# A change to a kernel

A Trainium2 kernel in Tile for eight cores. Each change is traced through the code before it is run; then its result is given, and at the end why.

## The inputs

The reference program's inputs, by name, type and shape, before any split over the cores:

~~~text
x: bfloat16 [16, 128, 512]
ctx_512: bfloat16 [16, 128, 128]
L0_ffn_gate_weight: bfloat16 [32, 512]
L0_ffn_e_bias: bfloat16 [32]
L0_ffn_w1: bfloat16 [32, 256, 512]
L0_ffn_w2: bfloat16 [32, 512, 256]
L0_ffn_w3: bfloat16 [32, 256, 512]
L0_ffn_shared_w1: bfloat16 [256, 512]
L0_ffn_shared_w2: bfloat16 [512, 256]
L0_ffn_shared_w3: bfloat16 [256, 512]
~~~

## The kernel

This version passes the check below. Parts that the changes do not touch are left out, as marked.

~~~python
import concourse.bass as bass
from concourse import mybir
FH = mybir.dt.float16
BF = mybir.dt.bfloat16
F32 = mybir.dt.float32
I32 = mybir.dt.int32
ALU = mybir.AluOpType
ACT = mybir.ActivationFunctionType
AX = mybir.AxisListType
CORES = ("core_a", "core_b", "hbm")
GROUPS = [list(range(8))]
D = 512
NE = 4
NT = 4
NF = 5
NS = NT * 128
NTOK = 2048
NPAD = NTOK + 128 * NF
EPS = 1e-5
def input_shard_spec():
    return {
        "x": (CORES, None, None),
        "ctx_512": (CORES, None, None),
        "L0_ffn_w1": (CORES, None, None),
        "L0_ffn_w2": (CORES, None, None),
        "L0_ffn_w3": (CORES, None, None),
    }
def kernel(tc, ins, outs):
# ... lines 29 to 31 left out
    xg = nc.dram_tensor("xg", [NPAD, D], BF)
    part = nc.dram_tensor("part", [NPAD, D], BF)
# ... lines 34 to 38 left out
    ):
        def ps_s(shape, name, dt=F32):
            return ps.tile(shape, dt, name=name, tag="s", bufs=2)
        def ps_tp(shape, name, dt=BF):
            return ps.tile(shape, dt, name=name, tag="tp", bufs=2)
        def ps_av(shape, name, dt=F32):
            return ps.tile(shape, dt, name=name, tag="av", bufs=2)
        xs = cst.tile([128, 2, D], BF, name="xs")
        cx = cst.tile([128, 2, 128], BF, name="cx")
# ... lines 48 to 50 left out
        gwn = cst.tile([32, D], BF, name="gwn")
        nc.scalar.dma_start(out=gwn[:], in_=ins["L0_ffn_gate_weight"][:, :])
        ebb = cst.tile([128, 32], BF, name="ebb")
        nc.scalar.dma_start(out=ebb[:], in_=ins["L0_ffn_e_bias"][:].unsqueeze(0).to_broadcast([128, 32]))
        NW = NE + 1
        natw = wts.tile([128, 3 * NW, 1024], BF, name="natw")
# ... lines 57 to 67 left out
        ident = cst.tile([128, 128], BF, name="ident")
        nc.vector.memset(ident[:], 1.0)
        nc.gpsimd.affine_select(ident[:], ident[:], pattern=[[-1, 128]], compare_op=ALU.is_equal, fill=0.0, base=0, channel_multiplier=1)
        mhalf = cst.tile([128, 2], F32, name="mhalf")
        nc.gpsimd.memset(mhalf[:], -0.5)
        cm = cst.tile([128, 2, 2, 8, 2, 2, 16], BF, name="cm")
        vx = cst.tile([128, 2, 8, 17], BF, name="vx")
        nc.vector.memzero(cm[:, 0])
        nc.vector.memzero(cm[:, 1])
        nc.vector.memset(vx[:, :, :, 16:17], 1.0)
        def copy_keys(b):
            for j in range(2):
                nc.gpsimd.tensor_copy(cm[:, b, j, :, :, j, :], cx[:, b, :].rearrange("p (k d) -> p k d", k=8).unsqueeze(2).to_broadcast([128, 8, 2, 16]))
        h1 = cst.tile([128, 2, D], F32, name="h1")
        q = cst.tile([128, 2, D], BF, name="q")
        qT = cst.tile([128, 2, 4, 128], BF, name="qT")
        kbd = cst.tile([128, 2, 4, 2, 128], BF, name="kbd")
        def stats(src, tag):
            st = wk.tile([128, 6], F32, name=tag + "st")
            nc.vector.bn_stats(st[:], src)
            mv = wk.tile([128, 2], F32, name=tag + "mv")
            nc.vector.bn_aggr(mv[:], st[:])
            ve = wk.tile([128, 1], F32, name=tag + "ve")
            nc.vector.tensor_scalar(out=ve[:], in0=mv[:, 1:2], scalar1=EPS, scalar2=None, op0=ALU.add)
            r = wk.tile([128, 1], F32, name=tag + "r")
            nc.gpsimd.tensor_tensor(r[:], ve[:], mhalf[:, 0:1], ALU.pow)
            return mv, r
        wT = wts.tile([128, NW, 3, 1024], BF, name="wT")
        w1T = [wT[:, e, 0].rearrange("p (c i) -> p c i", c=4) for e in range(NW)]
        w3T = [wT[:, e, 1].rearrange("p (c i) -> p c i", c=4) for e in range(NW)]
        w2T = [wT[:, e, 2].rearrange("p (k d) -> p k d", k=2) for e in range(NW)]
        def w_unit(e, i, eng):
            tile, cols = (ps_tp([128, 1024], "wtp"), 0) if eng == "v" else (ps_s([128, 1024], "wts", BF), 0)
            tp = tile[:]
# ... lines 102 to 111 left out
        wunits = [(e, i) for e in [NE, 0, 1, 2, 3] for i in range(3)]
        def scores(b, cc, gp):
            sp = ps_s([128, 2, 2, 2, 128], "sp")
            for c2 in range(2):
                for j in range(2):
                    for gi in range(2):
                        rows = slice(64 * gp + 32 * gi, 64 * gp + 32 * gi + 32)
                        nc.tensor.matmul(sp[:, gi, c2, j, :], lhsT=kbd[rows, b, 2 * cc + c2, j, :], rhs=qT[rows, b, 2 * cc + c2, :], start=True, stop=True)
            p = wk.tile([128, 2, 2, 2, 128], BF, name=f"pT{cc}{gp}")
            nc.scalar.activation(p[:], sp[:], ACT.Exp)
            return p
        def keysT(b):
            ktp = ps_tp([128, 4, 2, 128], "ktp")
            for c in range(4):
                for j in range(2):
                    nc.tensor.transpose(ktp[:, c, j, :], cm[:, b, j, 2 * c:2 * c + 2].rearrange("p k r j d -> p (k r j d)"), ident[:])
            nc.vector.tensor_copy(kbd[:, b, 0:2], ktp[:, 0:2])
            nc.scalar.activation(kbd[:, b, 2:4], ktp[:, 2:4], ACT.Copy)
        def queriesT(b):
            qtp = ps_tp([128, 4, 128], "qtp")
            for c in range(4):
                nc.tensor.transpose(qtp[:, c, :], q[:, b, 128 * c:128 * c + 128], ident[:])
            nc.vector.tensor_copy(qT[:, b], qtp[:])
        def make_q(b, mv, r):
            rq = wk.tile([128, 1], F32, name="rq")
            nc.vector.tensor_scalar(out=rq[:], in0=r[:], scalar1=0.25, scalar2=None, op0=ALU.mult)
            nc.vector.tensor_scalar(out=q[:, b, :], in0=xs[:, b, :], scalar1=mv[:, 0:1], scalar2=rq[:], op0=ALU.subtract, op1=ALU.mult)
        def normalise(b, pT, v=None, bs=None):
            if v is None:
                v, bs = vx[:, b], slice(b, b + 1)
            for hf in range(2):
                av = ps_av([128, 16, 17], "av")
                for hh in range(16):
                    h = 16 * hf + hh
                    c, g, j = h // 8, (h % 8) // 2, h % 2
                    nc.tensor.matmul(av[:, hh, :], lhsT=pT[c // 2][g // 2][:, g % 2, c % 2, j, :], rhs=v[:, h // 4, :], start=True, stop=True)
                rc = wk.tile([128, 16], F32, name="rc")
                nc.vector.reciprocal(rc[:], av[:, :, 16])
                at = wk.tile([128, 1, 256], F32, name="at")
                nc.vector.tensor_tensor(at[:, 0].rearrange("p (h d) -> p h d", d=16), av[:, :, 0:16], rc[:].unsqueeze(2).to_broadcast([128, 16, 16]), ALU.mult)
                cols = slice(256 * hf, 256 * hf + 256)
                nc.vector.tensor_tensor(h1[:, bs, cols], at[:], xs[:, bs, cols], ALU.add)
        ET = mybir.EngineType
        def take(n, eng):
            for _ in range(n):
                w_unit(*wunits.pop(0), eng)
        sel32 = cst.tile([128, 32], BF, name="sel32")
        eye2 = cst.tile([2, 2], F32, name="eye2")
        mx = cst.tile([128, 2], F32, name="mx")
        ksq = cst.tile([128, 2, 128], F32, name="ksq")
        qsq = [cst.tile([128, D], BF, name=f"qsq{b}") for b in range(2)]
        qn = cst.tile([128, 64], F32, name="qn")
        kn = cst.tile([128, 16], F32, name="kn")
        mxb = cst.tile([128, 2], BF, name="mxb")
        mr2 = cst.tile([2, 1], F32, name="mr2")
        mqs = cst.tile([1, 2], F32, name="mqs")
        safe = cst.tile([1, 1], F32, name="safe")
        unsafe = cst.tile([1, 1], I32, name="unsafe")
        zw = cst.tile([128, D], BF, name="zw")
        nc.vector.memset(zw[:], 0.0)
        def warm(n, dm):
            for _ in range(n):
                nc.tensor.matmul(dm[:], lhsT=zw[:, 0:128], rhs=zw[:], start=True, stop=True)
        with tc.manual_schedule(engines={ET.PE, ET.Activation, ET.DVE, ET.Pool}):
            dm = ps_av([128, D], "dm")
            warm(5, dm)
            copy_keys(0)
            s0 = stats(xs[:, 0, :], "l1")
            s1 = stats(xs[:, 1, :], "l1")
            copy_keys(1)
            for b in range(2):
                nc.gpsimd.tensor_copy(vx[:, b, :, 0:16], cx[:, b, :].rearrange("p (k d) -> p k d", k=8))
            keysT(0)
            warm(2, dm)
            make_q(0, *s0)
            queriesT(0)
            make_q(1, *s1)
            pA = {}
            pA[0, 0, 0] = scores(0, 0, 0)
            pA[0, 0, 1] = scores(0, 0, 1)
            keysT(1)
            queriesT(1)
            nc.gpsimd.tensor_tensor(ksq[:], cx[:], cx[:], ALU.mult)
            for b in range(2):
                nc.gpsimd.tensor_tensor(qsq[b][:], q[:, b], q[:, b], ALU.mult)
            nc.gpsimd.tensor_copy(eye2[:], ident[0:2, 0:2])
            pA[0, 1, 0] = scores(0, 1, 0)
            take(1, "v")
            nc.vector.tensor_reduce(kn[:], ksq[:].rearrange("p b (k d) -> p (b k) d", d=16), axis=AX.X, op=ALU.add)
            nc.vector.tensor_reduce(mx[:, 1:2], kn[:], axis=AX.X, op=ALU.max)
            pA[0, 1, 1] = scores(0, 1, 1)
            take(1, "v")
            gtp = ps_tp([128, 4, 32], "gtp")
            for c in range(4):
                nc.tensor.transpose(gtp[:, c, :], gwn[:, 128 * c:128 * c + 128], ident[0:32, 0:32])
            gwT = cst.tile([128, 4, 32], BF, name="gwT")
            nc.vector.tensor_copy(gwT[:], gtp[:])
            pA[1, 0, 0] = scores(1, 0, 0)
            take(1, "v")
            nc.vector.tensor_reduce(qn[:, 0:32], qsq[0][:].rearrange("p (h d) -> p h d", d=16), axis=AX.X, op=ALU.add)
            normalise(0, [[pA[0, c, g] for g in range(2)] for c in range(2)])
            pA[1, 0, 1] = scores(1, 0, 1)
            take(1, "v")
            nc.vector.tensor_reduce(qn[:, 32:64], qsq[1][:].rearrange("p (h d) -> p h d", d=16), axis=AX.X, op=ALU.add)
            nc.vector.tensor_reduce(mx[:, 0:1], qn[:], axis=AX.X, op=ALU.max)
            nc.vector.tensor_scalar(out=mxb[:], in0=mx[:], scalar1=1.02, scalar2=None, op0=ALU.mult)
            pA[1, 1, 0] = scores(1, 1, 0)
            take(1, "v")
            mp = ps_tp([2, 128], "mp")
            nc.tensor.transpose(mp[:], mxb[:], ident[:])
            nc.vector.tensor_reduce(mr2[:], mp[:], axis=AX.X, op=ALU.max)
            pA[1, 1, 1] = scores(1, 1, 1)
            take(1, "v")
            mq = ps_tp([1, 2], "mq", F32)
            nc.tensor.matmul(mq[:], lhsT=mr2[:], rhs=eye2[:], start=True, stop=True)
            nc.vector.tensor_copy(mqs[:], mq[:])
            nc.vector.tensor_scalar(out=safe[:], in0=mqs[:, 0:1], scalar1=mqs[:, 1:2], scalar2=3600.0, op0=ALU.mult, op1=ALU.is_le)
            nc.vector.tensor_scalar(out=unsafe[:], in0=safe[:], scalar1=-1.0, scalar2=1.0, op0=ALU.mult, op1=ALU.add)
            take(1, "v")
            with nc.allow_low_precision(reason="0/1 values"):
                nc.vector.tensor_reduce(sel32[:], ident[:].rearrange("p (g h) -> p h g", g=4), axis=AX.X, op=ALU.add)
            normalise(1, [[pA[1, c, g] for g in range(2)] for c in range(2)])
        slow = nc.values_load(unsafe[0:1, 0:1], min_val=0, max_val=1)
        with tc.If(slow > 0):
            with tc.For_i(0, 2, 1) as bi:
                qTf = wk.tile([128, 4, 128], BF, name="qTf", bufs=1)
                kf = wk.tile([128, 4, 2, 128], BF, name="kf", bufs=1)
                vf = wk.tile([128, 8, 17], BF, name="vf", bufs=1)
# ... lines 240 to 242 left out
                m = wk.tile([128, 4, 4, 2], F32, name="m")
                for g in range(4):
                    sp = ps_s([128, 4, 2, 128], "sp")
                    for c in range(4):
                        nc.tensor.matmul(sp[:, c], lhsT=qTf[32 * g:32 * g + 32, c, :], rhs=kf[32 * g:32 * g + 32, c].rearrange("p j t -> p (j t)"), start=True, stop=True)
                    nc.vector.tensor_reduce(m[:, :, g, :], sp[:], axis=AX.X, op=ALU.max)
                mn = wk.tile([128, 4, 32], BF, name="mn")
                nc.vector.tensor_scalar(out=mn[:], in0=m[:].rearrange("p c g j -> p (c g j)").unsqueeze(1).to_broadcast([128, 4, 32]), scalar1=-1.0, scalar2=None, op0=ALU.mult)
                mtp = ps_tp([128, 128], "mtp")
                nc.tensor.transpose(mtp[:], mn[:].rearrange("p a h -> p (a h)"), ident[:])
                mT = wk.tile([128, 128], BF, name="mT")
                nc.vector.tensor_copy(mT[:], mtp[:])
                pT = [[None, None], [None, None]]
                for cc in range(2):
                    for gp in range(2):
                        sp = ps_s([128, 2, 2, 2, 128], "sp")
                        for gi in range(2):
                            g = 2 * gp + gi
                            rows = slice(32 * g, 32 * g + 32)
                            for c2 in range(2):
                                c = 2 * cc + c2
                                for j in range(2):
                                    h = 8 * c + 2 * g + j
                                    nc.tensor.matmul(sp[:, gi, c2, j, :], lhsT=kf[rows, c, j, :], rhs=qTf[rows, c, :], start=True, stop=False)
                                    nc.tensor.matmul(sp[:, gi, c2, j, :], lhsT=sel32[rows, h:h + 1].to_broadcast([32, 128]), rhs=mT[rows, :], start=False, stop=True)
                        p = wk.tile([128, 2, 2, 2, 128], BF, name=f"pT{cc}{gp}")
                        nc.scalar.activation(p[:], sp[:], ACT.Exp)
                        pT[cc][gp] = p
                normalise(None, pT, vf, bass.ds(bi, 1))
        xrow = [cst.tile([128, D], BF, name=f"xrow{b}") for b in range(2)]
        xnT = cst.tile([128, 4, 2, 128], BF, name="xnT")
        identh = cst.tile([128, 128], FH, name="identh")
        nc.gpsimd.tensor_copy(identh[:], ident[:])
        cT = cst.tile([32, 2, 128], FH, name="cT")
        cme = cst.tile([128, 64], FH, name="cme")
        xgv = xg[0:NTOK, :].rearrange("(r b p) f -> r b p f", r=8, b=2)
        partv = part[0:NTOK, :].rearrange("(r b p) f -> r b p f", r=8, b=2)
        iota_i = cst.tile([128, NS], I32, name="iota_i")
        nc.gpsimd.iota(iota_i[:], pattern=[[1, NS]], base=1, channel_multiplier=0)
        iota1 = cst.tile([128, NS], FH, name="iota1")
        nc.gpsimd.tensor_copy(iota1[:], iota_i[:])
        dump_i = cst.tile([128, NF], I32, name="dump_i")
        nc.gpsimd.iota(dump_i[:], pattern=[[128, NF]], base=NTOK, channel_multiplier=1)
        dump = cst.tile([128, NF], F32, name="dump")
        nc.gpsimd.tensor_copy(dump[:], dump_i[:])
        tri = cst.tile([128, 2, 128], F32, name="tri")
# ... lines 289 to 292 left out
        emask = cst.tile([128, 4], F32, name="emask")
# ... lines 294 to 296 left out
        amask = cst.tile([128, 2], F32, name="amask")
        nc.gpsimd.tensor_tensor(amask[:], emask[:, 0:2], emask[:, 2:4], ALU.add)
        bc_i = cst.tile([128, 4], I32, name="bc_i")
        nc.gpsimd.iota(bc_i[:], pattern=[[-2048, 4]], base=-8192, channel_multiplier=64)
        bc_f = cst.tile([128, 4], F32, name="bc_f")
        nc.gpsimd.tensor_copy(bc_f[:], bc_i[:])
        basec = cst.tile([128, 4], FH, name="basec")
        nc.gpsimd.tensor_tensor(basec[:], bc_f[:], emask[:], ALU.mult)
        tc_i = cst.tile([128, 2], I32, name="tc_i")
        nc.gpsimd.iota(tc_i[:], pattern=[[-64, 2]], base=0, channel_multiplier=1)
        half2 = cst.tile([128, 2], F32, name="half2")
# ... lines 308 to 310 left out
        ones2 = cst.tile([128, 2], FH, name="ones2")
        nc.gpsimd.tensor_copy(ones2[:], half2[:])
        tc_f = cst.tile([128, 2], F32, name="tc_f")
        nc.gpsimd.tensor_copy(tc_f[:], tc_i[:])
        tcol2 = cst.tile([128, 2], FH, name="tcol2")
        nc.gpsimd.tensor_tensor(tcol2[:], tc_f[:], half2[:], ALU.mult)
        basea = cst.tile([128, 1], FH, name="basea")
        own = cst.tile([128, 4], F32, name="own")
        nc.gpsimd.tensor_tensor(own[:], basec[:], emask[:], ALU.mult)
        for e in range(1, 4):
            nc.gpsimd.tensor_tensor(own[:, 0:1], own[:, 0:1], own[:, e:e + 1], ALU.add)
        nc.gpsimd.tensor_copy(basea[:], own[:, 0:1])
        NK = 12
        ci = cst.tile([128, NK], I32, name="ci")
        nc.gpsimd.iota(ci[:], pattern=[[128, NK]], base=NS, channel_multiplier=0)
        thr = cst.tile([128, NK], F32, name="thr")
        nc.gpsimd.tensor_copy(thr[:], ci[:])
        ci2 = cst.tile([128, NF], I32, name="ci2")
        nc.gpsimd.iota(ci2[:], pattern=[[1, NF]], base=0, channel_multiplier=0)
        fio = cst.tile([128, NF], F32, name="fio")
        nc.gpsimd.tensor_copy(fio[:], ci2[:])
        zeros64 = cst.tile([128, 64], F32, name="zeros64")
        nc.gpsimd.memset(zeros64[:], 0.0)
        zrow = cst.tile([128, 2, D], BF, name="zrow")
# ... lines 335 to 337 left out
        for k in range(NF):
            rs = slice(NTOK + 128 * k, NTOK + 128 * k + 128)
            nc.sync.dma_start(out=part[rs, :], in_=zrow[:, 0, :])
            nc.sync.dma_start(out=xg[rs, :], in_=zrow[:, 0, :])
        with (
            tc.collective(replica_groups=GROUPS, shared_outs=[cme[:], xg[0:NTOK, :]], sems=3) as cc,
            tc.manual_schedule(engines={ET.PE, ET.Activation, ET.DVE}),
        ):
            sems = cc.sems
            incs = [None] * 3
            dm = ps_av([128, D], "dm")
            warm(8, dm)
            sB = [stats(h1[:, b, :], "l2") for b in range(2)]
            xns, xlos, xtps = [], [], []
            for b in range(2):
                mv, r = sB[b]
                xn = wk.tile([128, D], F32, name="xn")
                mr_ = wk.tile([128, 1], F32, name="mr_")
                nc.vector.tensor_scalar(out=mr_[:], in0=mv[:, 0:1], scalar1=r[:], scalar2=-1.0, op0=ALU.mult, op1=ALU.mult)
                nc.vector.tensor_scalar(out=xrow[b][:], in0=h1[:, b, :], scalar1=r[:], scalar2=mr_[:], op0=ALU.mult, op1=ALU.add)
                nc.scalar.activation(xn[:], h1[:, b, :], ACT.Identity, bias=mr_[:], scale=r[:])
                incs[b] = cc.remote_dma_broadcast_einops(xgv[:, b], xrow[b][:], remote_sem=sems[b], repeat="R p f -> S R p f")
                xtp = ps_tp([128, 2, 4, 128], "xtp")
                for c in range(4):
                    nc.tensor.transpose(xtp[:, 0, c, :], xrow[b][:, 128 * c:128 * c + 128], ident[:])
                xlo = wk.tile([128, D], BF, name="xlo")
                nc.vector.tensor_tensor(xlo[:], xn[:], xrow[b][:], ALU.subtract)
                xtps.append(xtp)
                xlos.append(xlo)
                warm(1, dm)
            lg = ps_av([128, 2, 32], "lg")
            for b in range(2):
                for c in range(4):
                    nc.tensor.transpose(xtps[b][:, 1, c, :], xlos[b][:, 128 * c:128 * c + 128], ident[:])
                xloT = wk.tile([128, 4, 128], BF, name="xloT")
                nc.vector.tensor_copy(xnT[:, :, b, :], xtps[b][:, 0])
                nc.scalar.activation(xloT[:], xtps[b][:, 1], ACT.Copy)
                warm(1, dm)
                for c in range(4):
                    nc.tensor.matmul(lg[:, b, :], lhsT=xnT[:, c, b, :], rhs=gwT[:, c, :], start=(c == 0), stop=False)
                for c in range(4):
                    nc.tensor.matmul(lg[:, b, :], lhsT=xloT[:, c, :], rhs=gwT[:, c, :], start=False, stop=(c == 3))
            G2 = [128, 2, 8]
            en = wk.tile([128, 2, 32], F32, name="en")
            nc.scalar.activation(en[:], lg[:], ACT.Exp, scale=-1.0)
            for _ in range(4):
                take(1, "a")
                warm(2, dm)
            nc.vector.tensor_scalar(out=en[:], in0=en[:], scalar1=1.0, scalar2=None, op0=ALU.add)
            sc = wk.tile([128, 2, 32], F32, name="sc")
            nc.vector.reciprocal(sc[:], en[:])
            sf = wk.tile([128, 2, 8, 4], F32, name="sf")
            nc.vector.tensor_tensor(sf[:].rearrange("p b g k -> p b (g k)"), sc[:], ebb[:].unsqueeze(1).to_broadcast([128, 2, 32]), ALU.add)
            hi = wk.tile([128, 2, 8, 2], F32, name="hi")
            lo = wk.tile([128, 2, 8, 2], F32, name="lo")
            nc.vector.tensor_tensor(hi[:], sf[:, :, :, 0:2], sf[:, :, :, 2:4], ALU.max)
            nc.vector.tensor_tensor(lo[:], sf[:, :, :, 0:2], sf[:, :, :, 2:4], ALU.min)
            t1 = wk.tile(G2, F32, name="t1")
            t2 = wk.tile(G2, F32, name="t2")
            t3 = wk.tile(G2, F32, name="t3")
# ... lines 398 to 401 left out
            gs = wk.tile(G2, F32, name="gs")
            nc.vector.tensor_tensor(gs[:], t1[:], t2[:], ALU.add)
            v8 = wk.tile(G2, F32, name="v8")
# ... lines 405 to 407 left out
            gr = wk.tile(G2, F32, name="gr")
            for b in range(2):
                nc.vector.match_replace(gr[:, b], v8[:, b], gs[:, b], -3.0e38)
            ms = wk.tile([128, 2, 8, 4], F32, name="ms")
            nc.vector.scalar_tensor_tensor(out=ms[:].rearrange("p b g k -> p (b g) k"), in0=gr[:].rearrange("p b g -> p (b g)").unsqueeze(2).to_broadcast([128, 16, 4]), scalar=-2.9e38, in1=sf[:].rearrange("p b g k -> p (b g) k"), op0=ALU.is_lt, op1=ALU.mult)
            v8b = wk.tile(G2, F32, name="v8b")
            mr = wk.tile([128, 2, 32], F32, name="mr")
            cw = wk.tile([128, 2, 32], F32, name="cw")
            sw = wk.tile([128, 2], F32, name="sw")
# ... lines 417 to 424 left out
            cwn = wk.tile([128, 2, 32], FH, name="cwn")
            nc.vector.tensor_tensor(cwn[:], cw[:], sw[:].unsqueeze(2).to_broadcast([128, 2, 32]), ALU.mult)
            ctp = ps_tp([32, 2, 128], "ctp", FH)
            for b in range(2):
                nc.tensor.transpose(ctp[:, b], cwn[:, b], identh[:])
            nc.vector.tensor_copy(cT[:], ctp[:])
            take(len(wunits), "a")
            warm(3, dm)
            incs[2] = cc.remote_dma_broadcast_einops(cme[:], cT[:].rearrange("e b t -> e (b t)"), remote_sem=sems[2], rearrange="R (S e) (g t) -> S (e R g) t", sizes={"e": 4, "g": 4})
            cc.wait_inc(sems[2], incs[2], acquire=[cme[:]])
            for b in range(2):
                cc.wait_inc(sems[b], incs[b], acquire=[xgv[:, b]])
        BC = lambda t, shape: t.to_broadcast(shape)
        mk = cst.tile([128, 64], F32, name="mk")
        cs = cst.tile([128, 64], F32, name="cs")
        mka = cst.tile([128, 2, 64], F32, name="mka")
        am = amask[:].unsqueeze(2).to_broadcast([128, 2, 64])
        off = cst.tile([128, 2], F32, name="off")
        oA = cst.tile([128, NS], FH, name="oA")
        oB = cst.tile([128, NS], FH, name="oB")
        vbd = cst.tile([128, 2, 64], FH, name="vbd")
        wbd = cst.tile([128, 2, 64], FH, name="wbd")
        bp2 = cst.tile([128, NT, 4], F32, name="bp2")
        idx = cst.tile([128, NT, NE], I32, name="idx")
        wv = cst.tile([128, NT, NE], F32, name="wv")
        nb = cst.tile([128, NE], F32, name="nb")
        ohs = [cst.tile([128, NS], FH, name=f"oh{pr}") for pr in range(2)]
        nc.gpsimd.tensor_tensor(wbd[:], cme[:].unsqueeze(1).to_broadcast([128, 2, 64]), am, ALU.mult)
        with tc.manual_schedule(engines={ET.PE, ET.Activation, ET.DVE}):
            nc.vector.tensor_scalar(out=mk[:], in0=cme[:], scalar1=0.0, scalar2=None, op0=ALU.is_gt)
            nc.vector.tensor_tensor_scan(cs[:], mk[:], zeros64[:], 0.0, ALU.add, ALU.add)
            nc.vector.tensor_tensor(mka[:], mk[:].unsqueeze(1).to_broadcast([128, 2, 64]), am, ALU.mult)
            offp = ps_tp([128, 2], "offp", F32)
            for i in range(2):
                nc.tensor.matmul(offp[:, i:i + 1], lhsT=tri[:, i], rhs=cs[:, 63:64], start=True, stop=True)
            nc.vector.tensor_copy(off[:], offp[:, 0:2])
            nc.vector.scalar_tensor_tensor(out=vbd[:], in0=cs[:].unsqueeze(1).to_broadcast([128, 2, 64]), scalar=off[:, 0:1], in1=mka[:], op0=ALU.add, op1=ALU.mult)
            nc.vector.tensor_scalar(out=oA[:], in0=iota1[:], scalar1=off[:, 0:1], scalar2=None, op0=ALU.is_gt)
            nc.vector.tensor_scalar(out=oB[:], in0=iota1[:], scalar1=off[:, 1:2], scalar2=-1.0, op0=ALU.is_gt, op1=ALU.mult)
            bp = ps_av([128, NT, 4], "bp")
            gps = []
            for pr in range(2):
                rw = slice(64 * pr, 64 * pr + 64)
                gp = ps_s([128, 2, 512], "gp")
                gps.append(gp)
                for o, st in ((oA, True), (oB, False)):
                    nc.tensor.matmul(gp[:, 0, :], lhsT=vbd[rw].rearrange("p a t -> p (a t)"), rhs=o[rw], start=st, stop=not st)
            ips = []
            for pr in range(2):
                nc.vector.tensor_tensor(ohs[pr][:], gps[pr][:, 0, :], iota1[:], ALU.is_equal)
                ip = ps_av([128, NT, 2], "ip")
                ips.append(ip)
                for j in range(NT):
                    nc.tensor.matmul(ip[:, j, :], lhsT=ohs[pr][:, 128 * j:128 * j + 128], rhs=tcol2[:], start=True, stop=True)
                if pr == 0:
                    for j in range(NT):
                        nc.tensor.matmul(bp[:, j, :], lhsT=oA[:, 128 * j:128 * j + 128], rhs=basec[:], start=True, stop=False)
                        nc.tensor.matmul(bp[:, j, :], lhsT=oB[:, 128 * j:128 * j + 128], rhs=basec[:], start=False, stop=True)
                    nc.vector.scalar_tensor_tensor(out=bp2[:], in0=bp[:], scalar=8192.0, in1=dump[:, 0:NT].unsqueeze(2).to_broadcast([128, NT, 4]), op0=ALU.add, op1=ALU.min)
                if pr == 0:
                    nc.vector.tensor_tensor(idx[:, :, 0:2], ips[0][:], bp2[:, :, 0:2], ALU.add)
                else:
                    nc.vector.tensor_tensor(idx[:, :, 2:4], ips[1][:], bp2[:, :, 2:4], ALU.add)
        for pr in range(2):
            rw = slice(64 * pr, 64 * pr + 64)
            for o, st in ((oA, True), (oB, False)):
                nc.tensor.matmul(gps[pr][:, 1, :], lhsT=wbd[rw].rearrange("p a t -> p (a t)"), rhs=o[rw], start=st, stop=not st)
            ow = wk.tile([128, NS], FH, name="ow")
            nc.vector.tensor_tensor(ow[:], gps[pr][:, 1, :], ohs[pr][:], ALU.mult)
            wvp = ps_av([128, NT, 2], "wvp")
            for j in range(NT):
                nc.tensor.matmul(wvp[:, j, :], lhsT=ow[:, 128 * j:128 * j + 128], rhs=ones2[:], start=True, stop=True)
            nc.vector.tensor_copy(wv[:, :, 2 * pr:2 * pr + 2], wvp[:])
        V = nc.vector
        S3 = [128, NE, NF]
        kx = cst.tile([128, NE, NK], F32, name="kx")
        X = cst.tile([128, NE], F32, name="X")
        Xc = cst.tile([128, NE], F32, name="Xc")
        Y = cst.tile([128, NE], F32, name="Y")
        c1 = cst.tile(S3, F32, name="c1")
        sel = cst.tile(S3, F32, name="sel")
        bs3 = cst.tile(S3, F32, name="bs3")
        basef = cst.tile([128, NF], F32, name="basef")
        selp = cst.tile([128, NF], F32, name="selp")
        thA = cst.tile([128, NF], F32, name="thA")
        thB = cst.tile([128, NF], F32, name="thB")
        flx = cst.tile([128, NF + 1 + NE], F32, name="flx")
        flxi = cst.tile([128, NF + 1 + NE], I32, name="flxi")
        sb0 = cst.tile([128, NE], F32, name="sb0")
        def plan():
            nbp = ps_av([128, NE], "nbp")
            nc.tensor.matmul(nbp[:], lhsT=cs[:, 63:64].to_broadcast([128, 128]), rhs=emask[:], start=True, stop=True)
            V.tensor_copy(nb[:], nbp[:])
            V.tensor_tensor(kx[:], nb[:].unsqueeze(2).to_broadcast([128, NE, NK]), thr[:].unsqueeze(1).to_broadcast([128, NE, NK]), ALU.is_gt)
            V.tensor_reduce(X[:], kx[:], axis=AX.X, op=ALU.add)
            V.tensor_tensor_scan(Xc[:], X[:], zeros64[:, 0:NE], 0.0, ALU.add, ALU.add)
            V.tensor_tensor(Y[:], Xc[:], X[:], ALU.subtract)
            fb = fio[:].unsqueeze(1).to_broadcast(S3)
            V.tensor_tensor(c1[:], Y[:].unsqueeze(2).to_broadcast(S3), fb, ALU.is_le)
            V.tensor_tensor(sel[:], Xc[:].unsqueeze(2).to_broadcast(S3), fb, ALU.is_gt)
            V.tensor_tensor(sel[:], sel[:], c1[:], ALU.mult)
            V.scalar_tensor_tensor(out=bs3[:], in0=Y[:].unsqueeze(2).to_broadcast(S3), scalar=-128.0, in1=thr[:, 0:NF].unsqueeze(1).to_broadcast(S3), op0=ALU.mult, op1=ALU.add)
            V.tensor_tensor(bs3[:], bs3[:], sel[:], ALU.mult)
            V.tensor_reduce(basef[:], bs3[:].rearrange("p e f -> p f e"), axis=AX.X, op=ALU.add)
            V.tensor_tensor(c1[:], sel[:], emask[:].unsqueeze(2).to_broadcast(S3), ALU.mult)
            V.tensor_reduce(selp[:], c1[:].rearrange("p e f -> p f e"), axis=AX.X, op=ALU.add)
            V.tensor_scalar(out=selp[:], in0=selp[:], scalar1=-8192.0, scalar2=8192.0, op0=ALU.mult, op1=ALU.add)
            V.tensor_tensor(selp[:], selp[:], basef[:], ALU.subtract)
            V.tensor_scalar(out=thA[:], in0=selp[:], scalar1=off[:, 0:1], scalar2=None, op0=ALU.add)
            V.tensor_scalar(out=thB[:], in0=selp[:], scalar1=off[:, 1:2], scalar2=None, op0=ALU.add)
            V.tensor_tensor(c1[:], sel[:], fio[:, 0:NE].unsqueeze(2).to_broadcast(S3), ALU.mult)
            V.tensor_reduce(flx[:, 0:NF], c1[:].rearrange("p e f -> p f e"), axis=AX.X, op=ALU.add)
            V.tensor_scalar(out=sb0[:], in0=Y[:], scalar1=float(NF), scalar2=None, op0=ALU.max)
            V.tensor_tensor(flx[:, NF + 1:], Xc[:], sb0[:], ALU.subtract)
            V.tensor_scalar(out=flx[:, NF + 1:], in0=flx[:, NF + 1:], scalar1=0.0, scalar2=None, op0=ALU.max)
            V.tensor_reduce(flx[:, NF:NF + 1], flx[:, NF + 1:], axis=AX.X, op=ALU.max)
            V.tensor_copy(flxi[:], flx[:])
            V.tensor_tensor(sb0[:], sb0[:], Y[:], ALU.subtract)
            V.tensor_scalar(out=sb0[:], in0=sb0[:], scalar1=128.0, scalar2=float(NS), op0=ALU.mult, op1=ALU.add)
        fA = cst.tile([128, NF, 128], FH, name="fA")
        fB = cst.tile([128, NF, 128], FH, name="fB")
        iotab = cst.tile([64, NF, 128], F32, name="iotab")
        v1 = cst.tile([128, 64], FH, name="v1")
        fo = cst.tile([64, NF, 128], FH, name="fo")
        fw = cst.tile([64, NF, 128], FH, name="fw")
        fidx = cst.tile([128, NF], I32, name="fidx")
        fwv = cst.tile([128, NF], F32, name="fwv")
        fbp = cst.tile([128, NF], F32, name="fbp")
        def further_lists():
            SF = [128, NF, 128]
            ib = iota1[:, 0:128].unsqueeze(1).to_broadcast(SF)
            V.tensor_tensor(fA[:], ib, thA[:].unsqueeze(2).to_broadcast(SF), ALU.is_gt)
            V.tensor_tensor(fB[:], ib, thB[:].unsqueeze(2).to_broadcast(SF), ALU.is_gt)
            V.tensor_tensor(fA[:], fA[:], fB[:], ALU.subtract)
            V.tensor_tensor(iotab[:], iota1[0:64, 0:128].unsqueeze(1).to_broadcast([64, NF, 128]), basef[0:64, :].unsqueeze(2).to_broadcast([64, NF, 128]), ALU.add)
            V.tensor_tensor(v1[:], vbd[:, 0], vbd[:, 1], ALU.add)
            for l, dst, oth, op in ((v1, fo, iotab, ALU.is_equal), (cme, fw, fo, ALU.mult)):
                gp = ps_s([64, 2, 512], "fgp")
                for h, (f0, f1) in enumerate(((0, 4), (4, NF))):
                    n = 128 * (f1 - f0)
                    nc.tensor.matmul(gp[:, h, 0:n], lhsT=l[:], rhs=fA[:, f0:f1].rearrange("p f s -> p (f s)"), start=True, stop=True)
                    V.tensor_tensor(dst[:, f0:f1].rearrange("p f s -> p (f s)"), gp[:, h, 0:n], oth[:, f0:f1].rearrange("p f s -> p (f s)"), op)
            bp = ps_av([128, NF], "fbpp")
            for f in range(NF):
                nc.tensor.matmul(bp[:, f:f + 1], lhsT=fA[:, f], rhs=basea[:], start=True, stop=True)
            V.scalar_tensor_tensor(out=fbp[:], in0=bp[:], scalar=8192.0, in1=dump[:], op0=ALU.add, op1=ALU.min)
            ip = ps_av([128, 2, NF], "fip")
            for f in range(NF):
                nc.tensor.matmul(ip[:, 0, f:f + 1], lhsT=fo[:, f], rhs=tcol2[0:64, 0:1], start=True, stop=True)
                nc.tensor.matmul(ip[:, 1, f:f + 1], lhsT=fw[:, f], rhs=ones2[0:64, 0:1], start=True, stop=True)
            V.tensor_tensor(fidx[:], ip[:, 0], fbp[:], ALU.add)
            V.tensor_copy(fwv[:], ip[:, 1])
        res = h1
        aS = cst.tile([128, 2, 256], BF, name="aS")
        def shared_up():
            for mm in range(2):
                gu = ps_s([128, 2, 512], "gus")
                for i, w in enumerate((w1T, w3T)):
                    for c in range(4):
                        nc.tensor.matmul(gu[:, i, 0:256], lhsT=w[NE][:, c, 128 * mm:128 * mm + 128], rhs=xnT[:, c].rearrange("p b t -> p (b t)"), start=(c == 0), stop=(c == 3))
                sg = wk.tile([128, 512], F32, name="sg")
                nc.scalar.activation(sg[:, 0:256], gu[:, 0, 0:256], ACT.Silu)
                nc.vector.tensor_tensor(aS[:, mm, :], sg[:, 0:256], gu[:, 1, 0:256], ALU.mult)
        def shared_down():
            for b in range(2):
                yp = ps_av([128, D], "yp")
                for k in range(2):
                    nc.tensor.matmul(yp[:], lhsT=aS[:, k, 128 * b:128 * b + 128], rhs=w2T[NE][:, k, :], start=(k == 0), stop=(k == 1))
                nc.vector.tensor_tensor(res[:, b, :], yp[:], h1[:, b, :], ALU.add)
        SYNC = mybir.DependencyInfo(mybir.DependencyClass.Sync, mybir.DependencyReason.DATA)
        prev, pprev = [], []
        xrs = {}
        def gather(key, icol):
            xr = wk.tile([128, D], BF, name="xr", bufs=8)
            nc.gpsimd.indirect_dma_start(out=xr[:], out_offset=None, in_=xg[:, :], in_offset=bass.IndirectOffsetOnAxis(ap=icol, axis=0))
            xrs[key] = xr
        def rowsT(key, xT, j):
            tp = ps_tp([128, 4, 128], "gtp2")
            for c in range(4):
                nc.tensor.transpose(tp[:, c, :], xrs[key][:, 128 * c:128 * c + 128], ident[:])
            nc.vector.tensor_copy(xT[:, :, 128 * j:128 * j + 128], tp[:])
        def ffn_tiles(w1, w3, w2, xT, idxs, wvs, same=False):
            nonlocal prev, pprev
            nt = len(idxs)
            n = 128 * nt
            aT = wk.tile([128, 2, NS], BF, name="aT")
            for mm in range(2):
                gu = ps_s([128, 2, 512], "gu")
                for i, w in enumerate((w1, w3)):
                    for c in range(4):
                        nc.tensor.matmul(gu[:, i, 0:n], lhsT=w[:, c, 128 * mm:128 * mm + 128], rhs=xT[:, c, 0:n], start=(c == 0), stop=(c == 3))
                sg = wk.tile([128, 512], F32, name="sg")
                nc.scalar.activation(sg[:, 0:n], gu[:, 0, 0:n], ACT.Silu)
                nc.vector.tensor_tensor(aT[:, mm, 0:n], sg[:, 0:n], gu[:, 1, 0:n], ALU.mult)
            if same:
                cur, prev = prev, pprev
            else:
                cur = []
            for j in range(nt):
                yp = ps_av([128, D], "yp")
                for k in range(2):
                    nc.tensor.matmul(yp[:], lhsT=aT[:, k, 128 * j:128 * j + 128], rhs=w2[:, k, :], start=(k == 0), stop=(k == 1))
                ys = wk.tile([128, D], BF, name="ys", bufs=6)
                if j == 1:
                    nc.vector.tensor_scalar(out=ys[:], in0=yp[:], scalar1=wvs[j], scalar2=None, op0=ALU.mult)
                else:
                    nc.scalar.activation(ys[:], yp[:], ACT.Copy, scale=wvs[j])
                sct = nc.gpsimd.indirect_dma_start(out=part[:, :], out_offset=bass.IndirectOffsetOnAxis(ap=idxs[j], axis=0), in_=ys[:], in_offset=None, compute_op=ALU.add)
                for o in cur:
                    tc.declare_no_dep(sct.ins, o.ins, reason="slots of one expert are distinct tokens")
                for o in prev:
                    tc.add_manual_dep(sct.ins, o.ins.name, SYNC, reason="same rows may be accumulated by the tiles before")
                cur.append(sct)
            pprev, prev = prev, cur
        def expert(e, parts):
            xT = wk.tile([128, 4, NS], BF, name="xT")
            for j0, j1 in parts:
                for j in range(j0, j1):
                    rowsT((e, j), xT, j)
                sl = slice(128 * j0, 128 * j1)
                ffn_tiles(w1T[e], w3T[e], w2T[e], xT[:, :, sl], [idx[:, j, e:e + 1] for j in range(j0, j1)], [wv[:, j, e:e + 1] for j in range(j0, j1)], j0 > 0)
        def further_weights():
            for f in range(NF):
                ef = nc.values_load(flxi[0:1, f:f + 1], min_val=0, max_val=NE - 1, engines=[ET.SP])
                nc.sync.dma_start(out=natw[:, 3 * f:3 * f + 3], in_=wT[:, bass.ds(ef, 1)].rearrange("p e u f -> p (e u) f"))
        def further(f):
            xT = wk.tile([128, 4, 128], BF, name="xTf")
            ic = fidx[:, f:f + 1]
            rowsT(("f", f), xT, 0)
            ffn_tiles(natw[:, 3 * f].rearrange("p (c i) -> p c i", c=4), natw[:, 3 * f + 1].rearrange("p (c i) -> p c i", c=4), natw[:, 3 * f + 2].rearrange("p (k d) -> p k d", k=2), xT, [ic], [fwv[:, f:f + 1]])
        tiles = []
        for u in ((0,), ("f", 0), (1,), ("f", 1), ("f", 2), (2,), ("f", 3), ("f", 4), (3,)):
            if len(u) == 2:
                tiles.append((u, fidx[:, u[1]:u[1] + 1]))
            else:
                tiles += [((u[0], j), idx[:, j, u[0]:u[0] + 1]) for j in range(NT)]
        def G(n):
            for _ in range(n):
                gather(*tiles.pop(0))
        ALL = [(0, NT)]
        with tc.manual_schedule(engines={ET.Pool}):
            G(4)
            shared_up()
            plan()
            further_weights()
            further_lists()
            G(4)
            expert(0, ALL)
            G(2)
            shared_down()
            further(0)
            G(2)
            expert(1, ALL)
            G(2)
            further(1)
            G(2)
            further(2)
            G(2)
            expert(2, ALL)
            G(2)
            further(3)
            G(1)
            further(4)
            expert(3, [(0, 2), (2, NT)])
        more = nc.values_load(flxi[0:1, NF:NF + 1], min_val=0, max_val=16)
        with tc.If(more > 0, preferred_fallthrough_block=False):
            sb = cst.tile([128, 1], F32, name="sb")
            for e in range(NE):
# ... lines 693 to 696 left out
                with tc.For_i(0, extra, 1):
                    iot = wk.tile([128, 128], F32, name="iot")
                    nc.vector.tensor_scalar(out=iot[:], in0=iota1[:, 0:128], scalar1=sb[:], scalar2=None, op0=ALU.add)
                    nc.vector.tensor_scalar(out=sb[:], in0=sb[:], scalar1=128.0, scalar2=None, op0=ALU.add)
                    xA = wk.tile([128, 128], FH, name="xA")
                    nc.vector.tensor_scalar(out=xA[:], in0=iot[:], scalar1=off[:, 0:1], scalar2=None, op0=ALU.is_gt)
                    xB = wk.tile([128, 128], FH, name="xB")
                    nc.vector.tensor_scalar(out=xB[:], in0=iot[:], scalar1=off[:, 1:2], scalar2=-1.0, op0=ALU.is_gt, op1=ALU.mult)
                    bp = ps_av([128, 1], "bpo")
                    nc.tensor.matmul(bp[:], lhsT=xA[:], rhs=basec[:, e:e + 1], start=True, stop=False)
                    nc.tensor.matmul(bp[:], lhsT=xB[:], rhs=basec[:, e:e + 1], start=False, stop=True)
                    bpo = wk.tile([128, 1], F32, name="bpo2")
                    nc.vector.scalar_tensor_tensor(out=bpo[:], in0=bp[:], scalar=8192.0, in1=dump[:, 0:1], op0=ALU.add, op1=ALU.min)
                    gp = ps_s([128, 2, 512], "gpo")
                    for i, l in enumerate((vbd, wbd)):
                        nc.tensor.matmul(gp[:, i, 0:128], lhsT=l[rw].rearrange("p a t -> p (a t)"), rhs=xA[rw], start=True, stop=False)
                        nc.tensor.matmul(gp[:, i, 0:128], lhsT=l[rw].rearrange("p a t -> p (a t)"), rhs=xB[rw], start=False, stop=True)
                    oho = wk.tile([128, 128], FH, name="oho")
                    nc.vector.tensor_tensor(oho[:], gp[:, 0, 0:128], iot[:], ALU.is_equal)
                    owo = wk.tile([128, 128], FH, name="owo")
                    nc.vector.tensor_tensor(owo[:], gp[:, 1, 0:128], oho[:], ALU.mult)
                    ipo = ps_av([128, 2], "ipo")
                    nc.tensor.matmul(ipo[:, 0:1], lhsT=oho[:], rhs=tcol2[:, a:a + 1], start=True, stop=True)
                    nc.tensor.matmul(ipo[:, 1:2], lhsT=owo[:], rhs=ones2[:, a:a + 1], start=True, stop=True)
                    idxo = wk.tile([128, 1], I32, name="idxo")
                    nc.vector.tensor_tensor(idxo[:], ipo[:, 0:1], bpo[:], ALU.add)
                    wvo = wk.tile([128, 1], F32, name="wvo")
                    nc.vector.tensor_copy(wvo[:], ipo[:, 1:2])
                    xr = wk.tile([128, D], BF, name="xr", bufs=8)
                    nc.gpsimd.indirect_dma_start(out=xr[:], out_offset=None, in_=xg[:, :], in_offset=bass.IndirectOffsetOnAxis(ap=idxo[:], axis=0))
                    tp = ps_tp([128, 4, 128], "gtp2")
                    for c in range(4):
                        nc.tensor.transpose(tp[:, c, :], xr[:, 128 * c:128 * c + 128], ident[:])
                    xTo = wk.tile([128, 4, 128], BF, name="xTo")
                    nc.vector.tensor_copy(xTo[:], tp[:])
                    aTo = wk.tile([128, 2, 128], BF, name="aTo")
                    for mm in range(2):
# ... lines 734 to 737 left out
                        sg = wk.tile([128, 512], F32, name="sg")
# ... lines 739 to 743 left out
                    ys = wk.tile([128, D], BF, name="ys", bufs=6)
                    nc.scalar.activation(ys[:], yp[:], ACT.Copy, scale=wvo[:])
                    sct = nc.gpsimd.indirect_dma_start(out=part[:, :], out_offset=bass.IndirectOffsetOnAxis(ap=idxo[:], axis=0), in_=ys[:], in_offset=None, compute_op=ALU.add)
                    for o in prev:
                        tc.add_manual_dep(sct.ins, o.ins.name, SYNC, reason="same rows may be accumulated by the last expert")
        a2 = [natw[:, 4 * b:4 * b + 4].rearrange("p u (r d) -> p (u r) d", r=2) for b in range(2)]
        fa = [cst.tile([128, 8, D], BF, name=f"fa_{b}") for b in range(2)]
        with tc.collective(replica_groups=GROUPS, shared_outs=a2 + [t[:] for t in fa], sems=4) as cc:
            sems = cc.sems
            incs = []
            for b in range(2):
                incs.append(cc.remote_dma_broadcast_einops(a2[b], partv[:, b], remote_sem=sems[b], rearrange="R S p f -> S p R f"))
                for o in prev:
                    tc.add_manual_dep(cc.last_trigger.ins, o.ins.name, SYNC, reason="every scatter of the last expert")
            for b in range(2):
                dm = ps_tp([128, D], "dm", F32)
                warm(24 if b == 0 else 2, dm)
                cc.wait_inc(sems[b], incs[b], acquire=[a2[b]])
                fin = cst.tile([128, D], BF, name=f"fin{b}")
                yp = ps_av([128, D], "yp")
                for rr in range(8):
                    nc.tensor.matmul(yp[:], lhsT=ident[:], rhs=a2[b][:, rr, :], start=(rr == 0), stop=(rr == 7))
                nc.vector.tensor_tensor(fin[:], yp[:], res[:, b, :], ALU.add)
                incs.append(cc.remote_dma_broadcast_einops(fa[b][:], fin[:], remote_sem=sems[2 + b], repeat="R p f -> S p R f"))
            for b in range(2):
                cc.wait_inc(sems[2 + b], incs[2 + b], acquire=[fa[b][:]])
# ... lines 770 to 772 left out
~~~

## The check

Each version is built for the chip and then run in the instruction-level simulator with its race detector on. The run must end, and the outputs must be finite and agree with the reference within bounds. A version can fail by a data race, a semaphore race, a deadlock, NaN or inf, wrong values, a read of memory that it has not written, or a refusal by the build. The simulator fills memory that was never written with NaN and refuses most reads of bytes that still belong to an earlier tile. Tile gives a tile its slot at its first write; tiles of one tag take their slots in the order in which the code first writes them, while other ready work may be reordered; a deadlock over slots is found when the kernel is built.

## Change 1, to the kernel above

~~~diff
--- before.py
+++ after.py
@@ -182,7 +182,7 @@
             for b in range(2):
                 nc.gpsimd.tensor_copy(vx[:, b, :, 0:16], cx[:, b, :].rearrange("p (k d) -> p k d", k=8))
             keysT(0)
-            warm(2, dm)
+            take(1, "a")
             make_q(0, *s0)
             queriesT(0)
             make_q(1, *s1)
@@ -208,28 +208,26 @@
             nc.vector.tensor_copy(gwT[:], gtp[:])
             pA[1, 0, 0] = scores(1, 0, 0)
             take(1, "v")
-            nc.vector.tensor_reduce(qn[:, 0:32], qsq[0][:].rearrange("p (h d) -> p h d", d=16), axis=AX.X, op=ALU.add)
+            pA[1, 0, 1] = scores(1, 0, 1)
             normalise(0, [[pA[0, c, g] for g in range(2)] for c in range(2)])
-            pA[1, 0, 1] = scores(1, 0, 1)
-            take(1, "v")
-            nc.vector.tensor_reduce(qn[:, 32:64], qsq[1][:].rearrange("p (h d) -> p h d", d=16), axis=AX.X, op=ALU.add)
+            pA[1, 1, 0] = scores(1, 1, 0)
+            take(2, "v")
+            pA[1, 1, 1] = scores(1, 1, 1)
+            take(2, "v")
+            for b in range(2):
+                nc.vector.tensor_reduce(qn[:, 32 * b:32 * b + 32], qsq[b][:].rearrange("p (h d) -> p h d", d=16), axis=AX.X, op=ALU.add)
             nc.vector.tensor_reduce(mx[:, 0:1], qn[:], axis=AX.X, op=ALU.max)
             nc.vector.tensor_scalar(out=mxb[:], in0=mx[:], scalar1=1.02, scalar2=None, op0=ALU.mult)
-            pA[1, 1, 0] = scores(1, 1, 0)
-            take(1, "v")
             mp = ps_tp([2, 128], "mp")
             nc.tensor.transpose(mp[:], mxb[:], ident[:])
             nc.vector.tensor_reduce(mr2[:], mp[:], axis=AX.X, op=ALU.max)
-            pA[1, 1, 1] = scores(1, 1, 1)
-            take(1, "v")
             mq = ps_tp([1, 2], "mq", F32)
             nc.tensor.matmul(mq[:], lhsT=mr2[:], rhs=eye2[:], start=True, stop=True)
+            with nc.allow_low_precision(reason="0/1 values"):
+                nc.vector.tensor_reduce(sel32[:], ident[:].rearrange("p (g h) -> p h g", g=4), axis=AX.X, op=ALU.add)
             nc.vector.tensor_copy(mqs[:], mq[:])
             nc.vector.tensor_scalar(out=safe[:], in0=mqs[:, 0:1], scalar1=mqs[:, 1:2], scalar2=3600.0, op0=ALU.mult, op1=ALU.is_le)
             nc.vector.tensor_scalar(out=unsafe[:], in0=safe[:], scalar1=-1.0, scalar2=1.0, op0=ALU.mult, op1=ALU.add)
-            take(1, "v")
-            with nc.allow_low_precision(reason="0/1 values"):
-                nc.vector.tensor_reduce(sel32[:], ident[:].rearrange("p (g h) -> p h g", g=4), axis=AX.X, op=ALU.add)
             normalise(1, [[pA[1, c, g] for g in range(2)] for c in range(2)])
         slow = nc.values_load(unsafe[0:1, 0:1], min_val=0, max_val=1)
         with tc.If(slow > 0):
@@ -346,25 +344,27 @@
             sems = cc.sems
             incs = [None] * 3
             dm = ps_av([128, D], "dm")
-            warm(8, dm)
+            take(1, "a")
+            warm(3, dm)
             sB = [stats(h1[:, b, :], "l2") for b in range(2)]
             xns, xlos, xtps = [], [], []
             for b in range(2):
                 mv, r = sB[b]
                 xn = wk.tile([128, D], F32, name="xn")
+                xns.append(xn)
                 mr_ = wk.tile([128, 1], F32, name="mr_")
                 nc.vector.tensor_scalar(out=mr_[:], in0=mv[:, 0:1], scalar1=r[:], scalar2=-1.0, op0=ALU.mult, op1=ALU.mult)
                 nc.vector.tensor_scalar(out=xrow[b][:], in0=h1[:, b, :], scalar1=r[:], scalar2=mr_[:], op0=ALU.mult, op1=ALU.add)
                 nc.scalar.activation(xn[:], h1[:, b, :], ACT.Identity, bias=mr_[:], scale=r[:])
                 incs[b] = cc.remote_dma_broadcast_einops(xgv[:, b], xrow[b][:], remote_sem=sems[b], repeat="R p f -> S R p f")
+            for b in range(2):
                 xtp = ps_tp([128, 2, 4, 128], "xtp")
                 for c in range(4):
                     nc.tensor.transpose(xtp[:, 0, c, :], xrow[b][:, 128 * c:128 * c + 128], ident[:])
                 xlo = wk.tile([128, D], BF, name="xlo")
-                nc.vector.tensor_tensor(xlo[:], xn[:], xrow[b][:], ALU.subtract)
+                nc.vector.tensor_tensor(xlo[:], xns[b][:], xrow[b][:], ALU.subtract)
                 xtps.append(xtp)
                 xlos.append(xlo)
-                warm(1, dm)
             lg = ps_av([128, 2, 32], "lg")
             for b in range(2):
                 for c in range(4):
@@ -428,8 +428,9 @@
             for b in range(2):
                 nc.tensor.transpose(ctp[:, b], cwn[:, b], identh[:])
             nc.vector.tensor_copy(cT[:], ctp[:])
-            take(len(wunits), "a")
-            warm(3, dm)
+            take(2, "a")
+            warm(2, dm)
+            assert not wunits
             incs[2] = cc.remote_dma_broadcast_einops(cme[:], cT[:].rearrange("e b t -> e (b t)"), remote_sem=sems[2], rearrange="R (S e) (g t) -> S (e R g) t", sizes={"e": 4, "g": 4})
             cc.wait_inc(sems[2], incs[2], acquire=[cme[:]])
             for b in range(2):
@@ -469,6 +470,9 @@
                 gps.append(gp)
                 for o, st in ((oA, True), (oB, False)):
                     nc.tensor.matmul(gp[:, 0, :], lhsT=vbd[rw].rearrange("p a t -> p (a t)"), rhs=o[rw], start=st, stop=not st)
+            for j in range(NT):
+                nc.tensor.matmul(bp[:, j, :], lhsT=oA[:, 128 * j:128 * j + 128], rhs=basec[:], start=True, stop=False)
+                nc.tensor.matmul(bp[:, j, :], lhsT=oB[:, 128 * j:128 * j + 128], rhs=basec[:], start=False, stop=True)
             ips = []
             for pr in range(2):
                 nc.vector.tensor_tensor(ohs[pr][:], gps[pr][:, 0, :], iota1[:], ALU.is_equal)
@@ -477,9 +481,6 @@
                 for j in range(NT):
                     nc.tensor.matmul(ip[:, j, :], lhsT=ohs[pr][:, 128 * j:128 * j + 128], rhs=tcol2[:], start=True, stop=True)
                 if pr == 0:
-                    for j in range(NT):
-                        nc.tensor.matmul(bp[:, j, :], lhsT=oA[:, 128 * j:128 * j + 128], rhs=basec[:], start=True, stop=False)
-                        nc.tensor.matmul(bp[:, j, :], lhsT=oB[:, 128 * j:128 * j + 128], rhs=basec[:], start=False, stop=True)
                     nc.vector.scalar_tensor_tensor(out=bp2[:], in0=bp[:], scalar=8192.0, in1=dump[:, 0:NT].unsqueeze(2).to_broadcast([128, NT, 4]), op0=ALU.add, op1=ALU.min)
                 if pr == 0:
                     nc.vector.tensor_tensor(idx[:, :, 0:2], ips[0][:], bp2[:, :, 0:2], ALU.add)
@@ -636,11 +637,14 @@
                     tc.add_manual_dep(sct.ins, o.ins.name, SYNC, reason="same rows may be accumulated by the tiles before")
                 cur.append(sct)
             pprev, prev = prev, cur
-        def expert(e, parts):
+        def rows(e, parts):
             xT = wk.tile([128, 4, NS], BF, name="xT")
+            for j in range(NT):
+                rowsT((e, j), xT, j)
+            return xT
+        def expert(e, parts, xT=None):
+            xT = xT or rows(e, parts)
             for j0, j1 in parts:
-                for j in range(j0, j1):
-                    rowsT((e, j), xT, j)
                 sl = slice(128 * j0, 128 * j1)
                 ffn_tiles(w1T[e], w3T[e], w2T[e], xT[:, :, sl], [idx[:, j, e:e + 1] for j in range(j0, j1)], [wv[:, j, e:e + 1] for j in range(j0, j1)], j0 > 0)
         def further_weights():
@@ -653,7 +657,7 @@
             rowsT(("f", f), xT, 0)
             ffn_tiles(natw[:, 3 * f].rearrange("p (c i) -> p c i", c=4), natw[:, 3 * f + 1].rearrange("p (c i) -> p c i", c=4), natw[:, 3 * f + 2].rearrange("p (k d) -> p k d", k=2), xT, [ic], [fwv[:, f:f + 1]])
         tiles = []
-        for u in ((0,), ("f", 0), (1,), ("f", 1), ("f", 2), (2,), ("f", 3), ("f", 4), (3,)):
+        for u in ((0,), (1,), ("f", 0), ("f", 1), (2,), ("f", 2), ("f", 3), ("f", 4), (3,)):
             if len(u) == 2:
                 tiles.append((u, fidx[:, u[1]:u[1] + 1]))
             else:
@@ -663,27 +667,26 @@
                 gather(*tiles.pop(0))
         ALL = [(0, NT)]
         with tc.manual_schedule(engines={ET.Pool}):
+            G(8)
+            shared_up()
+            xT0 = rows(0, ALL)
             G(4)
-            shared_up()
             plan()
             further_weights()
+            expert(0, ALL, xT0)
             further_lists()
+            xT1 = rows(1, ALL)
             G(4)
-            expert(0, ALL)
+            expert(1, ALL, xT1)
             G(2)
+            further(0)
             shared_down()
-            further(0)
-            G(2)
-            expert(1, ALL)
-            G(2)
+            G(1)
             further(1)
             G(2)
+            expert(2, ALL)
             further(2)
-            G(2)
-            expert(2, ALL)
-            G(2)
             further(3)
-            G(1)
             further(4)
             expert(3, [(0, 2), (2, NT)])
         more = nc.values_load(flxi[0:1, NF:NF + 1], min_val=0, max_val=16)
@@ -757,7 +760,7 @@
                     tc.add_manual_dep(cc.last_trigger.ins, o.ins.name, SYNC, reason="every scatter of the last expert")
             for b in range(2):
                 dm = ps_tp([128, D], "dm", F32)
-                warm(24 if b == 0 else 2, dm)
+                warm(7 if b == 0 else 0, dm)
                 cc.wait_inc(sems[b], incs[b], acquire=[a2[b]])
                 fin = cst.tile([128, D], BF, name=f"fin{b}")
                 yp = ps_av([128, D], "yp")
~~~

### Trace

1. Hunks in order.
   - Attention: `warm(2, dm)` becomes `take(1, "a")` (PSUM tag "s"). `scores(1,0,1)` moves before `normalise(0)`, takes are regrouped, and the `qn` and `sel32` reductions move.
   - Collective 1: a take and three warms replace eight warms. The `xn` tiles are kept in `xns`, and the xtp loop is split off.
   - End of collective 1: `take(2, "a")` and an assert.
   - Routing: the `bp` matmuls move ahead of the `ip` matmuls (tag "av").
   - `expert` is split into `rows` and `expert`.
   - The order of `tiles` changes: the four tiles of expert 1 now precede `("f", 0)`.
   - Main section: the calls of G, plan, further_lists and the experts are rearranged (tags xr, ys, xT, xTf, tp; index tile `fidx`).
   - Final collective: warms 24 and 2 become 7 and 0.

2. Weight units. `wunits` holds 5*3 = 15. Attention now takes 1+1+1+1+2+2 = 8, leaving 7. Collective 1 takes 1, then four times 1, then 2, which makes 7. `assert not wunits` holds. The interior of `w_unit` is partly left out. The printed tag choice sends "a" to "s" and "v" to "tp".

3. Does the early `take(1, "a")` trap an "s" slot? The tag has two slots. wts takes one, `scores(0,0,0)` the other, and `scores(0,0,1)` needs the first again. Its readers are meant to copy it into wT (lines left out), and no later "s" tile is among its printed inputs. The printed lines show no cycle.

4. Attention probabilities. `pT00` of b=0 and b=1 were already live together, because `scores(1,0,0)` preceded `normalise(0)`. Now `pT01` has the same pair live. Both tags come from `wk` with no bufs override, so the count that served `pT00` serves `pT01`. `scores(1,1,0)` follows `normalise(0)`, after which all b=0 tiles have been read. No further copy is needed.

5. Safety test. `qn` has both halves written by `for b in range(2)` before `nc.vector.tensor_reduce(mx[:, 0:1], qn[:]...`. `mx[:, 1:2]` is written earlier. The chain mxb, mp, mr2, mq, mqs, safe, unsafe stays in order. `sel32` is still written before the `If` that reads it. These moves close.

6. Collective 1. Are the two xn values live at once a problem? `xn` needs two copies until `xns[b][:]` is subtracted. Its pool is `wk`, which must already hold two `pT00` at once, so two copies exist. The xtp tiles fill both "tp" slots exactly as before, and `ctp` comes after their readers. Tag "av" holds dm and lg. The DVE read of `xrow[b]` and the PE transposes follow the DVE writes through tracked dependencies.

7. Routing. The code now first writes `bp`, then `ip` of pr=0, then `ip` of pr=1. The third tile needs one of two slots. bp is read by the `bp2` instruction and ip0 by `idx[:, :, 0:2]`, both on DVE in trip pr=0, before `ohs[1]` is formed. Neither waits for ip1. The start=True matmuls of bp clear bits in their own bank only. The Trainium skill on PSUM gives the zero region as the 2 KiB bank times the written quadrants, and each pair here finishes before the next column's start. This closes.

8. The gather list. By hand, `tiles` is now:
   - entries 0-3: (0,0) to (0,3)
   - entries 4-7: (1,0) to (1,3)
   - entry 8: ("f",0), entry 9: ("f",1)
   - entries 10-13: (2,0) to (2,3)
   - entries 14-16: f2, f3, f4
   - entries 17-20: (3,0) to (3,3)

   The calls pop 8+4+4+2+1+2 = 21, so the count is right.

9. What does each call read as its index? `G(8)` takes entries 0-7, whose columns come from `idx`, fully written in the routing section. Then come `shared_up()` and `rows(0, ALL)`, and then `G(4)`, which pops entries 8-11: f0, f1, (2,0), (2,1). The first two carry `fidx[:, 0:1]` and `fidx[:, 1:2]`. The instruction is `nc.gpsimd.indirect_dma_start(... in_offset=bass.IndirectOffsetOnAxis(ap=icol, axis=0))`, so it reads those columns as row numbers.

10. Who wrote `fidx` before that? Its allocation only names it. The one write among the printed lines is `V.tensor_tensor(fidx[:], ip[:, 0], fbp[:], ALU.add)` inside `further_lists()`. That call now comes after `G(4)`, `plan()`, `further_weights()` and `expert(0, ALL, xT0)`. `plan()` writes flx, thA, thB and basef but never `fidx`.

11. Could dependency tracking still put the write first? The gather is traced before the write, so the pair is recorded as a read followed by a write. The later write must wait for the earlier read, not the reverse. Reordering cannot repair this, since the order of the code defines which value is meant. In the earlier code, G(4) before `plan()` popped only expert 0's tiles, and f0 came in the G(4) after `further_lists()`. The new tile order puts two more positions under `fidx`, but G now runs twelve entries before the lists exist. The read therefore meets bytes of `fidx` with no prior write, and those become row offsets into `xg`.

12. Remaining: xr has 8 slots. After the second `G(4)` the live ones are f0, f1, (2,0)-(2,3), f2, f3, which is 8. `G(2)` then needs slots released by `rowsT` of f0 and f1 in `further(0)` and `further(1)`. `G(1)` needs (2,0), released in `expert(2)`. Those transposes sit on PE and DVE, which are outside `manual_schedule(engines={ET.Pool})`. They use "tp" tiles in code order and need no scatter from Pool. A cycle is therefore not forced, though the gathers now lean on PE running ahead.

13. Remaining: `xT or rows(...)` is given the tiles xT0 and xT1. `expert(3, [(0, 2), (2, NT)])` now transposes all four rows first, which fills the same columns. In the final collective `warm(0, dm)` leaves that dm unwritten and unread, so it claims no slot.

14. Weighing. The slot pressure of step 12 is a possibility that the free engines relieve. The read of `fidx` in steps 9 to 11 is certain on every schedule, since no write of it precedes the two gathers. The forecast is a read of memory never written, met at the gather for ("f", 0).

Verdict before the run: it reads memory that it has not written, or goes out of bounds (chance of passing: 3 in 100).

### Result

The version read memory that it had not written, or went out of bounds.

~~~text
concourse.bass_interp.WorkerFailure: Worker process crashed during simulation: 1 (exit code 1), 2 (exit code 1), 3 (exit code 1), 4 (exit code 1), 5 (exit code 1), 6 (exit code 1), 7 (exit code 1), 8 (exit code 1)
Worker 1 raised RuntimeError: Attempt to read data for sbuf tensor fidx_1094 (id: 173) accessed memory that's uninitialized
(The other workers' errors are in this exception's `raised`, and on stderr.)
~~~

## Trying a fix

Steps 9 to 11 found it: `fidx_1094` is the tile `fidx`, which the second pop, `G(4)`, reads for ("f", 0) and ("f", 1) before `further_lists()` writes it. A repair has to keep every `fidx` entry out of the first twelve; placing expert 2 there leaves the rearranged calls as they are.

~~~diff
--- before.py
+++ after.py
@@ -658,5 +658,5 @@
             ffn_tiles(natw[:, 3 * f].rearrange("p (c i) -> p c i", c=4), natw[:, 3 * f + 1].rearrange("p (c i) -> p c i", c=4), natw[:, 3 * f + 2].rearrange("p (k d) -> p k d", k=2), xT, [ic], [fwv[:, f:f + 1]])
         tiles = []
-        for u in ((0,), (1,), ("f", 0), ("f", 1), (2,), ("f", 2), ("f", 3), ("f", 4), (3,)):
+        for u in ((0,), (1,), (2,), ("f", 0), ("f", 1), ("f", 2), ("f", 3), ("f", 4), (3,)):
             if len(u) == 2:
                 tiles.append((u, fidx[:, u[1]:u[1] + 1]))
~~~

The first twelve gathers now read only `idx`; f0 to f3 come in the `G(4)` after `further_lists()`, then f4 and expert 3. All 21 entries are still popped, each before its use. The eight live `xr` tiles after that `G(4)` are the same set, but gather order now differs from release order. The later gathers wait for transposes on PE, which need no later Pool work, so a deadlock over slots looks unlikely. A second, hidden fault is the larger risk. Chance of passing: 82 in 100.

The patched version passed the check.

The run confirms that the early `fidx` read was the only fault the check finds here; it proves no hunk alone, and the patched version was not run on a chip. The patch cures the fault. It gives up the place of f0 and f1 ahead of expert 2 in the gather queue. "A repair has to keep every `fidx` entry out of the first twelve" is too strong: moving `plan()` and then `further_lists()` ahead of the second `G` would also write `fidx` in time (not run).

## Why change 1 failed

The rule comes from the check: a version can fail by a read of memory that it has not written. In Tile a read traced before a write takes what was there before it.

In the original kernel the first `G(4)` took only expert 0's tiles, and f0 came in the `G(4)` after `further_lists()`.

A chip would be harmed: by the code's order it would gather `xg` rows at leftover offsets (not run).

The trace in hindsight. Steps 9 to 11 decided it, by the true cause.

Step 11 is false in "puts two more positions under `fidx`": both orders hold five `fidx` entries. The change moved f0 from entry 4 to entry 8 and left f1 at 9, while `G` now ran twelve entries before the lists existed.

Step 12's doubt about xr slots is answered by the build: a deadlock over slots is found when the kernel is built, and the failing version was built and reached the simulator. The patched version has the same eight tiles live after its second `G(4)`, gathered in another order, and its later calls also need slots that code further down releases; it passes. Steps 2 and 3 rested partly on the left-out part of `w_unit`; the patched version passes with those hunks in place.

To carry over. When gathers are prefetched from a queue of tiles and either the queue order or the call counts change, pop the queue by hand and check that each index column is written, in code order, before the call that pops it.
